# A change to a kernel

A Trainium2 kernel in Tile. Each change is traced through the code before it is run; then its result is given, and at the end why.

## The inputs

From the reference program:

~~~python
kernel_name = 'mk_perceiver_d2_seqx_r4_8e91da'
~~~

The reference program's inputs, by name, type and shape:

~~~text
x: float32 [32, 64, 256]
ctx_1024: float32 [32, 1601, 256]
mask_BxS2_ik0: int32 [32, 1601]
L0_xattn_wq: float32 [256, 256]
L0_xattn_bq: float32 [256]
L0_xattn_wk: float32 [256, 256]
L0_xattn_bk: float32 [256]
L0_xattn_wv: float32 [256, 256]
L0_xattn_bv: float32 [256]
L0_xattn_wo: float32 [256, 256]
L0_xattn_bo: float32 [256]
L0_attn_basis_q: float32 [32, 256]
L0_attn_phase_q: float32 [256, 32]
L0_attn_amp_q: float32 [256, 32]
L0_attn_basis_k: float32 [32, 256]
L0_attn_phase_k: float32 [256, 32]
L0_attn_amp_k: float32 [256, 32]
L0_attn_basis_v: float32 [32, 256]
L0_attn_phase_v: float32 [256, 32]
L0_attn_amp_v: float32 [256, 32]
L0_attn_basis_o: float32 [32, 256]
L0_attn_phase_o: float32 [256, 32]
L0_attn_amp_o: float32 [256, 32]
L0_ffn_Wg: float32 [256, 1]
L0_ffn_Wq: float32 [256, 256]
L0_ffn_Wk: float32 [256, 256]
L0_ffn_Wv: float32 [256, 256]
L0_ffn_Wo: float32 [256, 256]
L1_xattn_q_w: float32 [256, 256]
L1_xattn_q_b: float32 [256]
L1_xattn_k_w: float32 [256, 256]
L1_xattn_k_b: float32 [256]
L1_xattn_v_w: float32 [256, 256]
L1_xattn_v_b: float32 [256]
L1_attn_ln_gamma: float32 [256]
L1_attn_ln_beta: float32 [256]
L1_attn_w_qkv: float32 [256, 3072]
L1_attn_w_out: float32 [1024, 256]
L1_attn_log_temp: float32 [1]
L1_ffn_Wq: float32 [256, 512]
L1_ffn_bq: float32 [512]
L1_ffn_bn_gamma: float32 [64]
L1_ffn_bn_beta: float32 [64]
L1_ffn_sub_key0: float32 [32, 32]
L1_ffn_sub_key1: float32 [32, 32]
L1_ffn_expert_down: float32 [256, 256]
L1_ffn_expert_up: float32 [256, 256]
~~~

## The kernel

This version passes the check below. Parts that the changes do not touch are left out, as marked.

~~~python
import math
from contextlib import ExitStack
import concourse.bass as bass
import concourse.tile as tile
from concourse import bass_isa, mybir
from concourse._compat import with_exitstack
from concourse.masks import make_identity
F32 = mybir.dt.float32
F32R = mybir.dt.float32r
BF16 = mybir.dt.bfloat16
I32 = mybir.dt.int32
AF = mybir.ActivationFunctionType
ALU = mybir.AluOpType
AX = mybir.AxisListType
PSUM = bass.MemoryType.PSUM
DRAM = bass.MemoryType.DRAM
P = 128
NB, NQ, D = 32, 64, 256
NT = NB * NQ // P
NTOK = NB * NQ
NG = NB // 4
NK = 1601
NCH = (NK + P - 1) // P
NKP = NCH * P
NKE = NK + 1
KEYGROUPS = [(0, 3), (3, 3), (6, 3), (9, 2), (11, 2)]
KG = 3 * P
NATGROUPS = [(0, 401), (401, 400), (801, 400), (1201, 400)]
PARTS = (0, 0, 0, 1, 1, 2)
QPARTS = (0, 1, 2, 0, 1, 0)
NH = 32
INNER = 1024
MAGIC = 12582912.0
NEG = -1.0e30
class Kernel:
    def __init__(self, ctx, tc, ins, out):
# ... lines 37 to 39 left out
        self.const = ctx.enter_context(tc.tile_pool(name="const", bufs=1))
        self.X = self.const.tile([P, NT, D], F32, tag="X", name="X")
        self.ident = self.const.tile([P, P], F32, tag="ident", name="ident")
        make_identity(nc, self.ident)
        self.identb = self.const.tile([P, P], BF16, tag="identb", name="identb")
        nc.vector.tensor_copy(self.identb, self.ident)
        self.mhalf = self.const.tile([P, NT], F32, tag="mhalf", name="mhalf")
        nc.gpsimd.memset(self.mhalf, -0.5)
        self.sc = ctx.enter_context(tc.tile_pool(name="sa1_sc", bufs=1))
        keep = ctx.enter_context(tc.tile_pool(name="keep", bufs=1, space=DRAM))
        self.hd = keep.tile([P, NT, D], F32, tag="hd", name="hd")
        self.wid = keep.tile([2, P, 3 * INNER], BF16, tag="wid", name="wid")
        self.wod = keep.tile([P, 8, D], BF16, tag="wod", name="wod")
        self.mh = self.const.tile([P, NT], F32, tag="mh", name="mh")
    def evac(self, dst, src):
        self.flip ^= 1
        if self.flip:
            self.nc.scalar.copy(dst, src)
        else:
            self.nc.vector.tensor_copy(dst, src)
    def load_natural(self, dst, src):
        self.nc.sync.dma_start(dst, src.rearrange("(n p) m -> p n m", p=P))
    def load_cols(self, pool, src, n, name):
        t = pool.tile([P, n], F32, tag=name, name=name)
        with self.nc.allow_non_contiguous_dma(reason="a bias, once"):
            self.nc.sync.dma_start(t, src.rearrange("(n p) -> p n", p=P))
        return t
    def load_row(self, pool, src, n, name):
        t = pool.tile([P, n], F32, tag=name, name=name)
        self.nc.sync.dma_start(t, src.unsqueeze(0).to_broadcast([P, n]))
        return t
    def load_weight(self, pool, name):
        w = pool.tile([P, 2, D], F32, tag=name, name=name)
        self.load_natural(w, self.ins[name])
        return w
    def load_weight_T(self, pool, ps, name):
        raw = pool.tile([P, 2, D], F32, tag="wraw", name=f"raw_{name}", bufs=2)
        self.load_natural(raw, self.ins[name])
        w = pool.tile([P, 2, D], F32, tag=name, name=name)
        for ic in range(2):
            tp = ps.tile([P, 512], F32, tag="mm", name=f"tp_{name}_{ic}")
            for oc in range(2):
                self.nc.tensor.transpose(
                    tp[:, oc * P : (oc + 1) * P], raw[:, oc, ic * P : (ic + 1) * P], self.ident
                )
            self.evac(w[:, ic, :], tp[:, :D])
        return w
    def inv_sqrt(self, pool, var, eps, name):
        nc = self.nc
        shape = list(var.shape)
        v = pool.tile(shape, F32, tag="isq_v", name=f"{name}_v")
        y = pool.tile(shape, F32, tag="isq_y", name=f"{name}_y")
        t = pool.tile(shape, F32, tag="isq_t", name=f"{name}_t")
# ... lines 93 to 100 left out
    def norm_stats(self, pool, src, name):
        nc = self.nc
        st = pool.tile([P, NT, 6], F32, tag="ln_st", name=f"{name}_st")
        mv = pool.tile([P, NT, 2], F32, tag="ln_mv", name=f"{name}_mv")
        for t in range(NT):
            nc.vector.bn_stats(st[:, t, :], src[:, t, :])
            nc.vector.bn_aggr(mv[:, t, :], st[:, t, :])
        return mv, self.inv_sqrt(pool, mv[:, :, 1], 1e-5, name)
    def layernorm_T(self, pool, ps, dst, name):
        nc = self.nc
        mv, rstd = self.norm_stats(pool, self.X, name)
        for g in range(4):
            xn = pool.tile([P, 4, D], F32, tag="ln_xn", name=f"{name}_xn{g}", bufs=2)
# ... lines 114 to 119 left out
            for cc in range(2):
                tp = ps.tile([P, 512], F32, tag="mm", name=f"{name}_tp{g}_{cc}")
# ... lines 122 to 126 left out
    def project(self, ps, w, xT, col, n, name):
        t = ps.tile([P, 512], F32, tag="mm", name=name)
        for cc in range(2):
            self.nc.tensor.matmul(
                t[:, :n], w[:, cc, col : col + P], xT[:, cc, :], start=(cc == 0), stop=(cc == 1)
            )
        return t
    def rsqrt(self, pool, var, eps, name):
        nc = self.nc
        shape = list(var.shape)
        v = pool.tile(shape, F32, tag="rq_v", name=f"{name}_v")
        y = pool.tile(shape, F32, tag="rq_y", name=f"{name}_y")
        t = pool.tile(shape, F32, tag="rq_t", name=f"{name}_t")
# ... lines 140 to 146 left out
    def split_fp32r(self, pool, src, name, tag):
        nc = self.nc
        hi = pool.tile(list(src.shape), F32R, tag=f"{tag}_hi", name=f"{name}_hi")
        lo = pool.tile(list(src.shape), F32R, tag=f"{tag}_lo", name=f"{name}_lo")
        nc.vector.tensor_copy(hi, src)
        nc.vector.tensor_tensor(lo, src, hi.bitcast(F32), ALU.subtract)
        return hi, lo
    def cosine(self, pool, dst, ph, name, tags):
# ... lines 155 to 159 left out
        n = pool.tile(shape, F32, tag=tags[0], name=f"{name}_n")
        r = pool.tile(shape, F32, tag=tags[1], name=f"{name}_r")
# ... lines 162 to 169 left out
    WNAMES = (
# ... lines 171 to 173 left out
    def load_x(self, t, n):
        xin = self.ins["x"].rearrange("b q d -> (b q) d").rearrange("(t p) d -> p t d", p=P)
        self.nc.sync.dma_start(self.X[:, t : t + n, :], xin[:, t : t + n, :])
    def biases(self, wp, n, which):
        b = self.WNAMES[n][3]
        got = []
        for x in which:
            full = self.ins[b % x if n else b + x]
            if x == "v":
                got.append(self.load_row(wp, full, D, f"b{x}{n}"))
            else:
                got.append(self.load_cols(wp, full, 2, f"b{x}{n}"))
        return got
    def stream_setup(self, wp, bg, bank):
# ... lines 188 to 193 left out
        self.wT = wp.tile([P, D], F32, tag="wT", name="wT")
        self.woT = wp.tile([NH, D], F32, tag="woT", name="woT")
        self.basT = wp.tile([P, 2, P], F32, tag="basT", name="basT")
        ph = bg.tile([P, 2, 4 * NH], F32, tag="kz", name="ph")
        am = bg.tile([P, 2, 4 * NH], F32, tag="pT", name="am")
        bas = bg.tile([P, D], F32, tag="kT", name="bas")
# ... lines 200 to 207 left out
        self.own = wp.tile([P, 8], F32, tag="own", name="own")
# ... lines 209 to 211 left out
        self.blk = wp.tile([P, P], F32, tag="blk", name="blk")
# ... lines 213 to 215 left out
        self.blkb = wp.tile([P, P], BF16, tag="blkb", name="blkb")
        nc.vector.tensor_copy(self.blkb, self.blk)
        yield
        self.eye = wp.tile([P, NQ], F32, tag="eye", name="eye")
        nc.vector.tensor_tensor(self.eye, self.ident[:, :64], self.ident[:, 64:], ALU.add)
        tri = bg.tile([P, P], F32, tag="oT", name="tri")
# ... lines 222 to 226 left out
        self.tri = wp.tile([P, NQ], F32, tag="tri", name="tri64")
# ... lines 228 to 230 left out
        self.v2 = wp.tile([P, 4, 8, 32], F32, tag="v2", name="v2")
        nc.gpsimd.memset(self.v2, 0.0)
        nc.gpsimd.memset(self.v2[:, :, :, 16:17], 1.0)
        w = bg.tile([P, 2, 4 * NH], F32, tag="e", name="w_holo")
# ... lines 235 to 239 left out
        for oc in range(2):
# ... lines 241 to 244 left out
        for oc in range(2):
# ... lines 246 to 258 left out
        for c0 in (0, half):
            n = min(half, NK - c0)
            mi = bg.tile([NB, half], I32, tag="kz", name=f"mi{c0}")
# ... lines 262 to 264 left out
            mf = bg.tile([NB, half], BF16, tag="pT", name=f"mf{c0}")
# ... lines 266 to 268 left out
    def temperature(self):
        nc, sc = self.nc, self.sc
        lt = sc.tile([P, 1], F32, tag="lt", name="sa1_lt")
# ... lines 272 to 276 left out
        tr = sc.tile([P, 1], F32, tag="tr", name="sa1_tr")
        tg = sc.tile([P, 1], F32, tag="tg", name="sa1_tg")
# ... lines 279 to 286 left out
    def affine_grids(self, bg):
        nc = self.nc
        self.gb = []
        for i, x in enumerate(("gamma", "beta")):
# ... lines 291 to 296 left out
            m = self.sc.tile([P, 1], F32, tag="gb_m", name=f"sa1_{x}_m")
# ... lines 298 to 300 left out
            t = bg.tile([P, D], F32, tag="sp", name=f"sa1_{x}_t")
# ... lines 302 to 306 left out
    def weight_pieces(self, which):
        if which == "L1_attn_w_qkv":
            return [
                (self.ins[which][i * P : (i + 1) * P, c : c + 256], self.wid[i, :, c : c + 256])
                for i in range(2) for c in range(0, 3 * INNER, 256)
            ]
        return [
            (
                self.ins[which][i * P : (i + 1) * P, :], self.wod[:, i, :]
            )
            for i in range(8)
        ]
    def weight_max(self, bg, which, got):
        nc = self.nc
        for i, (src, _) in enumerate(self.weight_pieces(which)):
            shape = [P] + list(src.shape)[1:]
            w = bg.tile(shape, F32, tag="sp", name=f"{which}_a{i}")
# ... lines 324 to 331 left out
    def weight_grid(self, which, got):
        m = self.all_max(self.sc, got, f"{which}_am")
        yield
        self.wscale[which] = self.grid(self.sc, m, f"{which}_g")
        yield
    def weight_round(self, bg, which):
        nc = self.nc
        for i, (src, dst) in enumerate(self.weight_pieces(which)):
            shape = [P] + list(src.shape)[1:]
            w = bg.tile(shape, F32, tag="sp", name=f"{which}_b{i}")
# ... lines 342 to 344 left out
            r = bg.tile(shape, BF16, tag="spr", name=f"{which}_r{i}")
# ... lines 346 to 350 left out
    def twice_normed(self, small, bg, t):
        nc = self.nc
        h = bg.tile([P, D], F32, tag="sp", name=f"sa1_h{t}")
        for i, src in enumerate((self.X[:, t, :], h)):
            name = f"sa1_n{i}_{t}"
            st = small.tile([P, 2, 6], F32, tag="st", name=f"{name}_st")
            mv = small.tile([P, 2, 2], F32, tag="mv", name=f"{name}_mv")
# ... lines 358 to 371 left out
    def stream(self):
        nc, tc, ins = self.nc, self.tc, self.ins
        with ExitStack() as ctx:
            def pool(tag, bufs=1, **kw):
                return ctx.enter_context(tc.tile_pool(name=f"st_{tag}", bufs=bufs, **kw))
# ... lines 377 to 389 left out
            ps_t = pool("pst", 2, space=PSUM)
            ps_m = pool("psm", 2, space=PSUM)
            ps_a = pool("psa", 1, space=PSUM)
            ctx.enter_context(tc.manual_schedule())
            self.rows = dram.tile([NB, 3, NKP], BF16, tag="rows", name="rows")
            self.wscale = {}
            acc = ps_a.tile([P, 8, NQ], F32, tag="acc", name="acc")
            nc.vector.memset(acc, 0.0)
            def layer(b):
                return b // NB
            def nrows(b):
                return (96, 98) if layer(b) == 0 else (97, 99)
            def bank(name):
                return ps_m.tile([P, 512], F32, tag="mm", name=name)
            def normed(g, name):
                x = self.X[:, 2 * g : 2 * g + 2, :]
                st = small.tile([P, 2, 6], F32, tag="st", name=f"{name}_st{g}")
                mv = small.tile([P, 2, 2], F32, tag="mv", name=f"{name}_mv{g}")
                for t in range(2):
                    nc.vector.bn_stats(st[:, t, :], x[:, t, :])
                    nc.vector.bn_aggr(mv[:, t, :], st[:, t, :])
                rstd = self.rsqrt(small, mv[:, :, 1], 1e-5, f"{name}_rs{g}")
                yield
                xn = bg.tile([P, 2, D], F32, tag="xn", name=f"{name}_xn{g}")
                for t in range(2):
                    nc.vector.tensor_scalar(
                        xn[:, t, :], x[:, t, :], mv[:, t, 0:1], rstd[:, t : t + 1],
                        ALU.subtract, ALU.mult,
                    )
                yield
                tp = bank(f"{name}_xt{g}")
                for cc in range(2):
                    for t in range(2):
                        nc.tensor.transpose(
                            tp[:, (2 * cc + t) * P : (2 * cc + t + 1) * P],
                            xn[:, t, cc * P : (cc + 1) * P], self.ident,
                        )
                xT = bg.tile([P, 2, 2 * P], F32, tag="xT", name=f"{name}_xT{g}")
                nc.scalar.copy(xT, tp.rearrange("p (c n) -> p c n", c=2))
                yield
                return xT
            def project(dst, w, xT, name):
                t = bank(name).rearrange("p (c n) -> p c n", c=2)
                for oc in range(2):
                    for cc in range(2):
                        nc.tensor.matmul(
                            t[:, oc, :], w[:, cc, oc * P : (oc + 1) * P], xT[:, cc, :],
                            start=(cc == 0), stop=(cc == 1),
                        )
                return t
            qsts = {}
            def queries(n, g):
                name = f"xa{n}"
                if g == 0 and n == 1:
                    self.load_natural(self.wq, ins[self.WNAMES[n][0]])
                xT = yield from normed(g, name)
                qp = project(None, self.wq, xT, f"{name}_qp{g}")
                qf = bg.tile([P, 2, 2 * P], F32, tag="qf", name=f"{name}_qf{g}")
                for oc in range(2):
                    nc.vector.tensor_scalar(
                        qf[:, oc, :], qp[:, oc, :], self.bq[n][:, oc : oc + 1],
                        0.25 if n else 1.0, ALU.add, ALU.mult,
                    )
                yield
                qs = bg.tile([P, 3, 2, 2 * P], BF16, tag="e", name=f"{name}_qs{g}")
                nc.vector.tensor_copy(qs[:, 0], qf)
                nc.gpsimd.tensor_tensor(qf, qf, qs[:, 0], ALU.subtract)
                yield
                nc.vector.tensor_copy(qs[:, 1], qf)
                nc.gpsimd.tensor_tensor(qs[:, 2], qf, qs[:, 1], ALU.subtract)
                yield
                qd = dq.tile([3, D, 2 * P], BF16, tag="qd", name=f"{name}_qd{g}")
                nc.sync.dma_start(qd.rearrange("s (c p) n -> p s c n", p=P), qs)
                yield
                yield
                q = kq.tile([P, 16, 2 * P], BF16, tag="qst", name=f"{name}_qst{g}")
                for s, part in enumerate(QPARTS):
                    nc.sync.dma_start(
                        q[16 * s : 16 * s + 16], qd[part].rearrange("(h d) n -> d h n", d=16)
                    )
                if n == 1:
                    nc.gpsimd.memset(q[96:97], 1.0)
                qsts[NG * n + g] = q
                yield
            def heads_out(raw, name, f=""):
# ... lines 475 to 480 left out
                rs = small.tile([P, 16], F32, tag="rs", name=f"{name}_rc")
                nc.vector.reciprocal(rs, tp[:, :, 16])
                o = bg.tile([P, 16, 16], F32, tag=f + "o", name=f"{name}_o")
# ... lines 484 to 488 left out
            def flipped(o, name, f=""):
                tp = bank(f"{name}_oT").rearrange("p (c n) -> p c n", n=P)
                for c in range(2):
                    nc.tensor.transpose(tp[:, c, :], o[:, c * P : (c + 1) * P], self.ident)
                oT = bg.tile([P, 2, P], F32, tag=f + "oT", name=f"{name}_oTs")
                nc.scalar.copy(oT, tp[:, :2, :])
                yield
                return oT
            def finish(n, t):
                name = f"xa{n}_{t}"
                raw = bg.tile([P, 8, NQ], F32, tag="fraw", name=f"{name}_raw")
# ... lines 500 to 518 left out
            def attention(g, name, qT, kT, mask, out):
                def own_keys(t, c):
                    kz = bg.tile([P, 2, 8, NQ], F32, tag="kz", name=f"{name}_kz{g}_{t}_{c}")
                    for b in range(2):
                        nc.gpsimd.tensor_tensor(
                            kz[:, b],
                            kT[:, c, (2 * t + b) * NQ : (2 * t + b + 1) * NQ]
                            .unsqueeze(1).to_broadcast([P, 8, NQ]),
                            self.own.unsqueeze(2).to_broadcast([P, 8, NQ]), ALU.mult,
                        )
                        yield
                    return kz
                for t in range(2):
                    e = bg.tile([P, 2, 8, NQ], F32, tag="e", name=f"{name}_e{g}_{t}")
                    kz = yield from own_keys(t, 0)
                    for c in range(2):
# ... lines 535 to 548 left out
                        mx = small.tile([P, 8], F32, tag="mx8", name=f"{name}_mx{g}_{t}_{c}")
# ... lines 550 to 558 left out
                    pT = bg.tile([P, 8, P], F32, tag="pT", name=f"{name}_pT{g}_{t}")
# ... lines 560 to 580 left out
                    raw = bg.tile([P, 8, NQ], F32, tag="kz", name=f"{name}_raw{g}_{t}")
# ... lines 582 to 601 left out
            def self0(g):
# ... lines 603 to 609 left out
                rT = bg.tile([3 * NH, 2 * P], F32, tag="oT", name=f"sa0_rT{g}")
# ... lines 611 to 618 left out
                qT = bg.tile([P, 2, 2 * P], F32, tag="qf", name=f"sa0_qT{g}")
# ... lines 620 to 627 left out
                kT = bg.tile([P, 2, 2 * P], F32, tag="kT", name=f"sa0_kT{g}")
# ... lines 629 to 632 left out
                def out(t, oT):
# ... lines 634 to 639 left out
                    ro = bg.tile([NH, P], F32, tag="ro", name=f"sa0_rs{g}_{t}")
# ... lines 641 to 648 left out
            def ffn0(g):
# ... lines 650 to 657 left out
                def two(tag):
                    return small.tile([P, 2], F32, tag=f"ff_{tag}", name=f"ff0_{tag}{g}")
                def wide(tag, dt=F32):
                    return bg.tile([P, 2, NQ], dt, tag=f"ff_{tag}", name=f"ff0_{tag}{g}")
# ... lines 662 to 704 left out
                qT = bg.tile([P, 2, 2 * P], F32, tag="qf", name=f"ff0_qT{g}")
# ... lines 706 to 708 left out
                kT = bg.tile([P, 2, 2 * P], F32, tag="kT", name=f"ff0_kT{g}")
# ... lines 710 to 714 left out
                def out(t, oT):
                    ao = bank(f"ff0_ao{g}_{t}")
                    for c in range(2):
                        nc.tensor.matmul(
                            ao[:, :D], oT[:, c, :], self.wff[3][:, c, :],
                            start=(c == 0), stop=(c == 1),
                        )
                    x = self.X[:, 2 * g + t, :]
                    nc.vector.scalar_tensor_tensor(
                        x, ao[:, :D], gsel[:, t : t + 1], x, ALU.mult, ALU.add
                    )
                    yield
                yield from attention(g, "ff0", qT, kT, mask, out)
            def load(b, g):
                c0, n = KEYGROUPS[g]
                raw = inp.tile([P, 2, KG], F32, tag="raw", name=f"raw{b}_{g}")
                nc.sync.dma_start(
                    raw[:, :, : n * P],
                    ins["ctx_1024"][b % NB, :, c0 * P : (c0 + n) * P].rearrange(
                        "(c p) n -> p c n", p=P
                    ),
                )
                return raw
            def split(b, g, raw):
                n = KEYGROUPS[g][1] * P
                hi = inp.tile([P, 2, KG], F32R, tag="chi", name=f"chi{b}_{g}")
                lo = inp.tile([P, 2, KG], F32R, tag="clo", name=f"clo{b}_{g}")
                nc.vector.tensor_copy(hi[:, :, :n], raw[:, :, :n])
                nc.gpsimd.tensor_tensor(
                    lo[:, :, :n], raw[:, :, :n], hi[:, :, :n].bitcast(F32), ALU.subtract
                )
                return hi, lo
            kds, vs, ksts = {}, {}, {}
            seq = [(b, g) for b in range(2 * NB) for g in range(len(KEYGROUPS))]
            def weight(n, x):
                raw = inp.tile([P, 2, D], F32, tag="raw", name=f"wraw{n}_{x}")
                self.load_natural(raw, ins[self.WNAMES[n][x]])
                return raw
            def cut(raw, n, x):
                return self.split_fp32r(wp, raw, f"w{n}_{x}", f"w{x}")
            def projections():
# ... lines 756 to 760 left out
                for i, (b, g) in enumerate(seq):
                    c0, n = KEYGROUPS[g]
                    k0 = c0 * P
                    m = min(n * P, NKE - k0)
                    if b % NB == 0 and g == 0:
                        parts[i + 1] = split(*seq[i + 1], raws.pop(i + 1))
                        if b == 0:
# ... lines 768 to 771 left out
                    if g == 0:
                        kds[b] = dkv.tile([3, D, NKP], BF16, tag="kd", name=f"kd{b}")
                        vs[b] = []
                    v = vp_.tile(
                        [P, n, 16, 17], F32, tag=f"v{g}", name=f"v{b}_{g}", bufs=3 if g < 2 else 2
                    )
                    nc.gpsimd.memset(v[:, :, :, 16:17], 1.0)
                    vs[b] += [v[:, i0] for i0 in range(n)]
                    if i + 2 < len(seq):
                        raws[i + 2] = load(*seq[i + 2])
                    if i + 1 < len(seq) and i + 1 in raws:
                        parts[i + 1] = split(*seq[i + 1], raws.pop(i + 1))
                    hi, lo = parts.pop(i)
                    ks = work.tile([P, 3, 2, KG], BF16, tag="ks", name=f"ks{b}_{g}")
                    r = work.tile([P, 2, KG], F32, tag="kr", name=f"kr{b}_{g}", bufs=1)
                    bias = self.bk[layer(b)]
                    for oc in range(2):
                        kp = ps_m.tile([P, 512], F32, tag="mm", name=f"kp{b}_{g}_{oc}")
                        o = slice(oc * P, (oc + 1) * P)
                        j = 0
                        for cc in range(2):
                            for w, x in ((0, hi), (0, lo), (1, hi)):
                                nc.tensor.matmul(
                                    kp[:, :m], wk[w][:, cc, o], x[:, cc, :m],
                                    start=(j == 0), stop=(j == 5),
                                )
                                j += 1
                        nc.scalar.activation(
                            ks[:, 0, oc, :m], kp[:, :m], AF.Identity, bias=bias[:, oc : oc + 1]
                        )
                        nc.vector.scalar_tensor_tensor(
                            r[:, oc, :m], kp[:, :m], bias[:, oc : oc + 1], ks[:, 0, oc, :m],
                            ALU.add, ALU.subtract,
                        )
# ... lines 806 to 814 left out
                    for i0 in range(0, n, 2):
                        two = min(2, n - i0)
                        vp = ps_m.tile([P, 2, D], F32, tag="mm", name=f"vp{b}_{g}_{i0}")
                        for i1 in range(two):
                            o = slice((i0 + i1) * P, (i0 + i1 + 1) * P)
                            j = 0
                            for cc in range(2):
                                for x, w in ((hi, 0), (hi, 1), (lo, 0)):
                                    nc.tensor.matmul(
                                        vp[:, i1, :], x[:, cc, o], wv[w][:, cc, :],
                                        start=(j == 0), stop=(j == 5),
                                    )
                                    j += 1
                        nc.scalar.copy(
                            v[:, i0 : i0 + two, :, :16],
                            vp[:, :two, :].rearrange("p c (h d) -> p c h d", d=16),
                        )
                        yield 6 * two * D
            PER_BATCH = sum(
                12 * max(min(n * P, NKE - c0 * P), P) + 6 * D * n for c0, n in KEYGROUPS
            )
            def fetch(u):
                b, q4 = divmod(u, 4)
                first, NA = (1, 98) if layer(b) == 0 else (0, 99)
                k = kp_.tile([P, 4, NKE], BF16, tag="kst", name=f"kst{u}")
                for s, part in enumerate(PARTS):
                    nc.sync.dma_start(
                        k[16 * s : 16 * s + 16, :, :NK],
                        kds[b][part, 64 * q4 : 64 * q4 + 64, :NK].rearrange(
                            "(h d) n -> d h n", d=16
                        ),
                    )
                nc.sync.dma_start(
                    k[96:NA, :, :NK],
                    self.rows[b % NB, first:, :NK].unsqueeze(1).to_broadcast([NA - 96, 4, NK]),
                )
                ksts[u] = k
            def tokens(u):
                b, q4 = divmod(u, 4)
                return qsts[b // 4], 4 * q4, slice((b % 4) * NQ, (b % 4 + 1) * NQ)
            def maxima(u):
                q, h0, tok = tokens(u)
                k = ksts[u]
                NR, NA = nrows(u // 4)
                mx = small.tile([P, 2, 4], F32, tag="mx", name=f"mx{u}")
                for p in range(2):
                    for g, (k0, n) in enumerate(NATGROUPS):
                        sp = ps_n.tile([P, 512], F32, tag="sp", name=f"sp{u}_{p}_{g}")
                        for j in range(2):
                            nc.tensor.matmul(
                                sp[64 * j : 64 * j + 64, :n], q[:NR, h0 + 2 * p + j, tok],
                                k[:NR, 2 * p + j, k0 : k0 + n], start=True, stop=True,
                            )
                        nc.vector.tensor_reduce(mx[:, p, g : g + 1], sp[:, :n], AX.X, ALU.max)
                        yield
                neg = small.tile([P, 2], F32, tag="neg", name=f"neg{u}")
                mm = small.tile([P, 2, 3], BF16, tag="mm", name=f"mm{u}")
                nc.gpsimd.memset(mm[:, :, 0:1], 1.0)
                nc.vector.tensor_reduce(neg, mx, AX.X, ALU.max, negate=True)
                nc.vector.tensor_copy(mm[:, :, 1], neg)
                nc.vector.tensor_tensor(mm[:, :, 2], neg, mm[:, :, 1], ALU.subtract)
                yield
                rp = ps_t.tile([P, 512], F32, tag="tp", name=f"rp{u}")
                for p in range(2):
                    nc.tensor.matmul(
                        rp[96:NA, p * P : (p + 1) * P], mm[:, p, 99 - NA :], self.identb,
                        start=True, stop=True,
                    )
                nc.scalar.copy(
                    q[96:NA, h0 : h0 + 4, tok],
                    rp[96:NA, : 2 * P].rearrange("p (h n) -> p h n", n=NQ),
                )
                yield
            def probabilities(u, i):
                q, h0, tok = tokens(u)
                k = ksts[u]
                NA = nrows(u // 4)[1]
                two = min(2, NCH - 2 * i)
                m = min(P, NK - 2 * i * P)
                sp = ps_t.tile([P, 2, 4, NQ], F32, tag="tp", name=f"tp{u}_{i}")
# ... lines 895 to 901 left out
                e = pt.tile([P, 2, 4, NQ], F32, tag="e", name=f"e{u}_{i}")
                nc.scalar.activation(e[:m, :two], sp[:m, :two], AF.Exp)
                return e
            def weighted(u, i, e):
                b, q4 = divmod(u, 4)
                slot = 2 * q4 + b % 2
                v = vs[b]
                for c in range(2 * i, min(2 * i + 2, NCH)):
                    m = min(P, NK - c * P)
                    for h in range(4):
                        nc.tensor.matmul(
                            acc[32 * h : 32 * h + 17, slot, :], v[c][:m, 4 * q4 + h, :],
                            e[:m, c - 2 * i, h, :], start=(c == 0), stop=(c == NCH - 1),
                        )
            NU = 2 * NB * 4
            proj = projections()
            made = [0]
            def keys_values(target):
                while made[0] < target * PER_BATCH:
                    got = next(proj, None)
                    if got is None:
                        return
                    made[0] += got
            ends, spare, groups, current = [], [], [], []
            def prepare():
                yield from self.affine_grids(bg)
                for which, n in (("L1_attn_w_qkv", 24), ("L1_attn_w_out", 8)):
                    got = self.sc.tile([P, n], F32, tag=f"wm{n}", name=f"{which}_m")
                    yield from self.weight_max(bg, which, got)
                    yield from self.weight_grid(which, got)
                    yield from self.weight_round(bg, which)
                yield from self.temperature()
            def end_step():
                for queue in (ends, spare):
                    while queue:
                        n, t, steps = queue[0]
                        if next(steps, True) is None:
                            return
                        queue.pop(0)
                        if n == 1:
                            spare.append((2, t, self.twice_normed(small, bg, t)))
                        elif n == 0 and t % 2 == 1:
                            g = t // 2
                            groups.append((128 + 16 * g - 2, self0(g)))
                            groups.append((128 + 16 * g - 1, ffn0(g)))
            def group_step():
                while current or groups:
                    if not current:
                        groups.sort(key=lambda x: x[0])
                        current.append(groups.pop(0)[1])
                    if next(current[0], True) is None:
                        return
                    current.pop()
# ... lines 955 to 957 left out
            self.wq = wp.tile([P, 2, D], F32, tag="wq", name="wq")
            self.load_natural(self.wq, ins[self.WNAMES[0][0]])
            self.bq, self.bk, self.bv = self.biases(wp, 0, "q"), self.biases(wp, 0, "k"), []
            ones = bg.tile([NB, NKP], BF16, tag="e", name="ones")
# ... lines 962 to 966 left out
            steps = queries(0, 0)
            while made[0] < PER_BATCH:
                next(steps, None)
                made[0] += next(proj)
            for _ in steps:
                pass
            fetch(0)
            fetch(1)
            LEAD = 1.5
            keys_values(1.3)
            for _ in maxima(0):
                pass
            keys_values(LEAD)
            groups.append((15, self.stream_setup(wp, bg, bank)))
            late = []
            for u in range(NU):
                b, q4 = divmod(u, 4)
                if u == 132:
                    spare.append((2, 0, prepare()))
                if u % 16 == 1 and u + 15 < NU:
                    groups.append((u + 15, queries(*divmod((u + 15) // 16, NG))))
                if 2 <= u + 2 < NU and u + 2 not in ksts:
                    fetch(u + 2)
                nat = maxima(u + 1) if u + 1 < NU else iter(())
                for i in range(4):
                    now = []
# ... lines 993 to 996 left out
                    for done in late:
                        weighted(*done)
                        if done[1] == 6 and done[0] % 8 == 7:
                            n, t = divmod(done[0] // 8, NT)
                            ends.append((n, t, finish(n, t)))
# ... lines 1002 to 1004 left out
                    group_step()
                    keys_values(LEAD + (4 * u + i + 1) / 16.0)
# ... lines 1007 to 1011 left out
            ends.append((1, NT - 1, finish(1, NT - 1)))
            while ends or spare:
                end_step()
            assert not groups and not current
    def all_max(self, pool, cols, name):
        nc = self.nc
        part = pool.tile([P, 1], F32, tag="am_part", name=f"{name}_part")
        got = pool.tile([P, 1], F32, tag=name, name=name)
        nc.vector.tensor_reduce(part, cols, AX.X, ALU.max)
        nc.gpsimd.partition_all_reduce(got, part, P, bass_isa.ReduceOp.max)
        return got
    def grid(self, pool, m, name):
        nc = self.nc
        m2 = pool.tile([P, 1], F32, tag="gr_m", name=f"{name}_m")
        f = pool.tile([P, 1], F32, tag="gr_f", name=f"{name}_f")
        c = pool.tile([P, 1], F32, tag="gr_c", name=f"{name}_c")
        s = pool.tile([P, 1], F32, tag=f"{name}_s", name=f"{name}_s")
        inv = pool.tile([P, 1], F32, tag=f"{name}_i", name=f"{name}_i")
# ... lines 1030 to 1033 left out
        for _ in range(3):
# ... lines 1035 to 1038 left out
    def times(self, pool, a, b, name):
        t = pool.tile([P, 1], F32, tag=name, name=name)
        self.nc.vector.tensor_tensor(t, a, b, ALU.mult)
        return t
    def below(self, pool, k, name):
        c = pool.tile([P, 1], F32, tag=name, name=name)
        self.nc.vector.tensor_scalar(c, k, 1.0, 0.5, ALU.min, ALU.mult)
        self.nc.vector.tensor_scalar(c, c, -0.5, None, ALU.add)
        return c
    def floor_ints(self, pool, dst, x, k, c, name):
        nc = self.nc
        t = pool.tile(list(x.shape), F32, tag="fi_t", name=f"{name}_t")
        nc.scalar.activation(t, x, AF.Identity, bias=c, scale=k)
        nc.vector.tensor_scalar(dst, t, MAGIC, MAGIC, ALU.add, ALU.subtract)
    def floor_to(self, pool, dst, x, factor, name):
        nc = self.nc
        shape = list(x.shape)
        t = pool.tile(shape, F32, tag="fl_t", name=f"{name}_t")
        r = pool.tile(shape, BF16, tag="fl_r", name=f"{name}_r")
        g = pool.tile(shape, BF16, tag="fl_g", name=f"{name}_g")
        nc.vector.tensor_scalar(t, x, factor, MAGIC, ALU.mult, ALU.add)
        nc.vector.tensor_scalar(r, t, MAGIC, 127.0, ALU.subtract, ALU.min)
        nc.vector.scalar_tensor_tensor(g, x, factor, r, ALU.mult, ALU.is_lt)
        nc.gpsimd.tensor_tensor(dst, r, g, ALU.subtract)
    def round_to(self, pool, dst, x, factor, name):
        nc = self.nc
        t = pool.tile(list(x.shape), F32, tag="rd_t", name=f"{name}_t", bufs=2)
        nc.vector.tensor_scalar(t, x, factor, MAGIC, ALU.mult, ALU.add)
        nc.vector.tensor_scalar(dst, t, MAGIC, 127.0, ALU.subtract, ALU.min)
    def exact_exp(self, pool, x, name):
        nc = self.nc
        n = pool.tile([P, 1], F32, tag="ex_n", name=f"{name}_n")
        r = pool.tile([P, 1], F32, tag="ex_r", name=f"{name}_r")
        p = pool.tile([P, 1], F32, tag="ex_p", name=f"{name}_p")
        e = pool.tile([P, 1], I32, tag="ex_e", name=f"{name}_e")
# ... lines 1074 to 1084 left out
    def l1_self(self):
        nc, tc, ins = self.nc, self.tc, self.ins
        INNER = 1024
        with ExitStack() as ctx:
            sc = self.sc
            temp = self.temp
            keep = ctx.enter_context(tc.tile_pool(name="sa1_keep", bufs=1))
            wout = keep.tile([P, 8, D], BF16, tag="wout", name="sa1_wout")
            v2 = keep.tile([P, NB, 512], BF16, tag="v2", name="sa1_v2")
            rz = keep.tile([P, NT, 2, 8], F32, tag="rz", name="sa1_rz")
            negb = keep.tile([P, P], BF16, tag="negb", name="sa1_negb")
            nc.vector.tensor_scalar(negb, self.ident, -1.0, None, ALU.mult)
            late = ctx.enter_context(ExitStack())
            with ExitStack() as qk:
                with ExitStack() as hw:
                    hwp = hw.enter_context(tc.tile_pool(name="sa1_hw", bufs=1, side="right"))
                    hT = hwp.tile([P, 2, NTOK], BF16, tag="hT", name="sa1_hT")
                    wi = hwp.tile([P, 2, 3 * INNER], BF16, tag="wi", name="sa1_wi")
                    s_h, s_w, s_o = self.l1_grids(sc, hT, wi, wout)
                    qkp = qk.enter_context(tc.tile_pool(name="sa1_qk", bufs=1))
                    qT = qkp.tile([P, 8, NTOK], BF16, tag="qT", name="sa1_qT")
                    kT = qkp.tile([P, 8, NTOK], BF16, tag="kT", name="sa1_kT")
                    fl = hw.enter_context(tc.tile_pool(name="sa1_fl", bufs=3, side="right"))
                    ps = hw.enter_context(tc.tile_pool(name="sa1_ps", bufs=4, space=PSUM))
                    def qkv_T(oc, g, name):
                        t = ps.tile([P, 2, 512], F32, tag="mm", name=name)
                        for cc in range(2):
                            for i in range(2):
                                n = (2 * g + i) * 512
                                nc.tensor.matmul(
                                    t[:, i, :], wi[:, cc, oc * P : (oc + 1) * P],
                                    hT[:, cc, n : n + 512], start=(cc == 0), stop=(cc == 1),
                                )
                        return t
                    mx = sc.tile([P, 48], F32, tag="mxq", name="sa1_mxq")
# ... lines 1120 to 1139 left out
                    for b2 in range(NB // 2):
                        t = ps.tile([P, 2, 512], F32, tag="mm", name=f"sa1_v{b2}")
# ... lines 1142 to 1155 left out
                ep = late.enter_context(tc.tile_pool(name="sa1_e", bufs=1, side="right"))
                e = ep.tile([P, NT, 2, 8, NQ], F32, tag="e", name="sa1_e")
                fl = qk.enter_context(tc.tile_pool(name="sa1_fl2", bufs=2))
                ps = qk.enter_context(tc.tile_pool(name="sa1_ps2", bufs=4, space=PSUM))
                def dots(t, name):
                    d = ps.tile([P, 2, 8, NQ], F32, tag="mm", name=name)
                    for j in range(2):
                        r = slice(64 * j, 64 * j + 64)
                        for p in range(8):
                            for b2 in range(2):
                                n = (2 * t + b2) * NQ
                                nc.tensor.matmul(
                                    d[64 * b2 : 64 * b2 + 64, j, p, :], qT[r, p, n : n + NQ],
                                    kT[r, p, n : n + NQ], start=True, stop=True,
                                )
                    return d
                mx = sc.tile([P, NT], F32, tag="mxd", name="sa1_mxd")
# ... lines 1173 to 1183 left out
                for t in range(NT):
                    d = dots(t, f"sa1_dq{t}").rearrange("p j a k -> p (j a) k")
                    y = fl.tile([P, 16, NQ], F32, tag="y", name=f"sa1_y{t}")
                    r = fl.tile([P, 16, NQ], BF16, tag="r", name=f"sa1_r{t}")
                    g = fl.tile([P, 16, NQ], BF16, tag="g", name=f"sa1_g{t}")
                    f = fl.tile([P, 16, NQ], BF16, tag="f", name=f"sa1_f{t}")
                    top = fl.tile([P, 16], F32, tag="top", name=f"sa1_top{t}")
# ... lines 1191 to 1207 left out
            fl = ctx.enter_context(tc.tile_pool(name="sa1_fl3", bufs=2))
            mx = sc.tile([P, NT], F32, tag="mxo", name="sa1_mxo")
            with tc.tile_pool(name="sa1_pst", bufs=2, space=PSUM) as ps_t, tc.tile_pool(
                name="sa1_pso", bufs=2, space=PSUM
            ) as ps_o:
                for t in range(NT):
                    et = e[:, t].rearrange("p j a k -> p (j a) k")
                    x_ = fl.tile([P, 16, NQ], F32, tag="x", name=f"sa1_x{t}")
# ... lines 1216 to 1221 left out
                    r = fl.tile([P, 2, 4, P], BF16, tag="r", name=f"sa1_ra{t}")
                    g = fl.tile([P, 2, 4, P], BF16, tag="g", name=f"sa1_ga{t}")
# ... lines 1224 to 1228 left out
                    tp = ps_t.tile([P, 2, 4, P], F32, tag="tp", name=f"sa1_tp{t}")
# ... lines 1230 to 1238 left out
                    aT = fl.tile([P, 2, 4, P], BF16, tag="aT", name=f"sa1_aT{t}")
                    nc.scalar.copy(aT, tp)
                    ox = ps_o.tile([P, 2, 4, P], F32, tag="ox", name=f"sa1_ox{t}")
# ... lines 1242 to 1265 left out
            fop = ctx.enter_context(tc.tile_pool(name="sa1_fo", bufs=1))
            fo = fop.tile([P, NT, D], F32, tag="fo", name="sa1_fo")
            mf = sc.tile([P, NT // 2], F32, tag="mxf", name="sa1_mxf")
            with tc.tile_pool(name="sa1_psf", bufs=4, space=PSUM) as ps:
                for t2 in range(NT // 2):
                    fp = ps.tile([P, 2, D], F32, tag="mm", name=f"sa1_fp{t2}")
                    for i in range(2):
                        t = 2 * t2 + i
                        oi = fl.tile([P, 8, P], BF16, tag="oi", name=f"sa1_oi{t}")
# ... lines 1275 to 1293 left out
            for g in range(4):
                f = fl.tile([P, 4, D], BF16, tag="ff", name=f"sa1_ff{g}")
# ... lines 1296 to 1298 left out
    def l1_grids(self, sc, hT, wi, wout):
        nc, tc = self.nc, self.tc
        with ExitStack() as ctx:
            pool = ctx.enter_context(tc.tile_pool(name="sa1_g", bufs=1))
            fl = ctx.enter_context(tc.tile_pool(name="sa1_gf", bufs=2))
            ps = ctx.enter_context(tc.tile_pool(name="sa1_gps", bufs=4, space=PSUM))
            h = pool.tile([P, NT, D], F32, tag="h", name="sa1_h")
# ... lines 1306 to 1311 left out
            for g in range(8):
                hi = fl.tile([P, 2, D], BF16, tag="hi", name=f"sa1_hi{g}")
                self.floor_to(fl, hi, h[:, 2 * g : 2 * g + 2, :], i_h, f"sa1_fh{g}")
                for cc in range(2):
                    tp = ps.tile([P, 2, P], BF16, tag="tpb", name=f"sa1_ht{g}_{cc}")
# ... lines 1317 to 1325 left out
    def l1_ffn(self):
        nc, tc, ins = self.nc, self.tc, self.ins
        NE, NKEY, PAD = 256, 32, 36
        SENT, HIT = -1.0e30, 1.0e30
        with ExitStack() as ctx:
            one = ctx.enter_context(tc.tile_pool(name="pk_one", bufs=1))
            hT = one.tile([P, 2, NTOK], F32, tag="hT", name="pk_hT")
            qT = one.tile([P, 4, NTOK], F32, tag="qT", name="pk_qT")
            G = one.tile([P, NT, NE], F32, tag="G", name="pk_G")
            kbd = one.tile([P, P], F32, tag="kbd", name="pk_kbd")
            grp = one.tile([P, 4], F32, tag="grp", name="pk_grp")
            up = one.tile([P, 2, D], F32, tag="up", name="pk_up")
            self.load_natural(up, ins["L1_ffn_expert_up"])
            n2 = one.tile([P, NT, 16], F32, tag="n2", name="pk_n2")
# ... lines 1340 to 1342 left out
            with tc.tile_pool(name="pk_p", bufs=1) as pool, tc.tile_pool(
                name="pk_ps", bufs=4, space=PSUM
            ) as ps:
                wq = pool.tile([P, 2, 512], F32, tag="wq", name="pk_wq")
                self.load_natural(wq, ins["L1_ffn_Wq"])
                bq = self.load_cols(pool, ins["L1_ffn_bq"], 4, "pk_bq")
                gam = pool.tile([P, 1], F32, tag="gam", name="pk_gam")
                bet = pool.tile([P, 1], F32, tag="bet", name="pk_bet")
# ... lines 1351 to 1354 left out
                sk = pool.tile([P, NKEY], F32, tag="sk", name="pk_sk")
                for i in range(4):
                    nc.sync.dma_start(sk[32 * i : 32 * i + 32], ins[f"L1_ffn_sub_key{i % 2}"])
                sq = pool.tile([P, NKEY], F32, tag="sq", name="pk_sq")
                kn = pool.tile([P, 1], F32, tag="kn", name="pk_kn")
# ... lines 1360 to 1365 left out
                ks = pool.tile([P, 4, NKEY], F32, tag="ks", name="pk_ks")
                for i in range(4):
                    nc.vector.tensor_scalar(ks[:, i, :], sk, grp[:, i : i + 1], None, ALU.mult)
                tp = ps.tile([P, 512], F32, tag="mm", name="pk_kt")
# ... lines 1370 to 1372 left out
                st = pool.tile([P, 4, 4, 6], F32, tag="st", name="pk_st")
# ... lines 1374 to 1381 left out
                mv = pool.tile([P, 4, 2], F32, tag="mv", name="pk_mv")
                for c in range(4):
                    nc.vector.bn_aggr(mv[:, c, :], st[:, c].rearrange("p a b -> p (a b)"))
                av = pool.tile([P, 2, 64], F32, tag="av", name="pk_av")
# ... lines 1386 to 1391 left out
                t1 = pool.tile([P, 1], F32, tag="t1", name="pk_t1")
                mean = pool.tile([P, 1], F32, tag="mean", name="pk_mean")
                nc.vector.tensor_reduce(t1, mv[:, :, 0], AX.X, ALU.add)
                mp = ps.tile([P, 512], F32, tag="mm", name="pk_mp")
                nc.tensor.matmul(mp[:, :1], avf, t1, start=True, stop=True)
                nc.vector.tensor_copy(mean, mp[:, :1])
                dm = pool.tile([P, 4], F32, tag="dm", name="pk_dm")
# ... lines 1399 to 1402 left out
                vp = ps.tile([P, 512], F32, tag="mm", name="pk_vp")
                nc.tensor.matmul(vp[:, :1], avf, t1, start=True, stop=True)
                var = pool.tile([P, 1], F32, tag="var", name="pk_var")
# ... lines 1406 to 1408 left out
                for tg in range(4):
                    sl = slice(tg * 512, (tg + 1) * 512)
                    np_ = ps.tile([P, 4, 4, 4], F32, tag="mm", name=f"pk_np{tg}")
                    for c in range(4):
# ... lines 1413 to 1415 left out
                        q2 = pool.tile([P, 512], F32, tag="q2", name=f"pk_q2{tg}_{c}", bufs=2)
# ... lines 1417 to 1429 left out
                for t in range(NT):
                    gp = ps.tile([P, 512], F32, tag="mm", name=f"pk_gp{t}")
# ... lines 1432 to 1437 left out
            work = ctx.enter_context(tc.tile_pool(name="pk_w", bufs=2))
            ps_s = ctx.enter_context(tc.tile_pool(name="pk_pss", bufs=2, space=PSUM))
            ps_t = ctx.enter_context(tc.tile_pool(name="pk_pst", bufs=2, space=PSUM))
            ps_o = ctx.enter_context(tc.tile_pool(name="pk_pso", bufs=2, space=PSUM))
            outv = self.out.rearrange("b q d -> (b q) d").rearrange("(t p) d -> t p d", p=P)
            for t in range(NT):
                sp = ps_s.tile([P, 16, NKEY], F32, tag="sp", name=f"pk_sp{t}")
# ... lines 1445 to 1449 left out
                s = work.tile([P, 16, PAD], F32, tag="s", name=f"pk_s{t}")
# ... lines 1451 to 1455 left out
                m8 = work.tile([P, 16, 8], F32, tag="m8", name=f"pk_m8{t}")
# ... lines 1457 to 1459 left out
                hit = work.tile([P, 16, PAD], F32, tag="hit", name=f"pk_hit{t}")
                for g in range(16):
                    nc.vector.match_replace(hit[:, g, :], m8[:, g, :], s[:, g, :], HIT)
                w = work.tile([P, 16, NKEY], F32, tag="w", name=f"pk_wt{t}")
# ... lines 1464 to 1467 left out
                z = work.tile([P, 16], F32, tag="z", name=f"pk_z{t}")
# ... lines 1469 to 1473 left out
                pr = work.tile([P, 8, 8, NKEY], F32, tag="pr", name=f"pk_pr{t}")
# ... lines 1475 to 1479 left out
                we = work.tile([P, NE], F32, tag="we", name=f"pk_we{t}")
# ... lines 1481 to 1483 left out
                rest = work.tile([P, 1], F32, tag="rest", name=f"pk_rest{t}")
# ... lines 1485 to 1489 left out
                tp = ps_t.tile([P, 2, P], F32, tag="tp", name=f"pk_tp{t}")
                for ec in range(2):
                    nc.tensor.transpose(tp[:, ec, :], we[:, ec * P : (ec + 1) * P], self.ident)
                aT = work.tile([P, 2, P], F32, tag="aT", name=f"pk_aT{t}")
                nc.scalar.copy(aT, tp)
                op = ps_o.tile([P, 512], F32, tag="op", name=f"pk_op{t}")
# ... lines 1496 to 1499 left out
                y = work.tile([P, D], F32, tag="y", name=f"pk_y{t}")
                nc.vector.tensor_tensor(y, op[:, :D], self.X[:, t, :], ALU.add)
                nc.sync.dma_start(outv[t], y)
    def run(self):
        self.stream()
        self.l1_self()
        self.l1_ffn()
@with_exitstack
def kernel_body(ctx: ExitStack, tc: tile.TileContext, ins: dict, out: bass.AP):
    Kernel(ctx, tc, ins, out).run()
def kernel(**inputs):
# ... lines 1511 to 1515 left out
    for name, value in inputs.items():
# ... lines 1517 to 1523 left out
        ins[name] = nc.dram_tensor(
            f"in_{name}_dram", a.shape, mybir.dt.from_np(a.dtype), kind="ExternalInput"
        ).ap()
    out = nc.dram_tensor("out_0_dram", (NB, NQ, D), F32, kind="ExternalOutput").ap()
# ... lines 1528 to 1532 left out
~~~

## The check

Each version is built for the chip and then run in the instruction-level simulator with its race detector on. The run must end, and the outputs must be finite and agree with the reference within bounds. A version can fail by a data race, a semaphore race, a deadlock, NaN or inf, wrong values, a read of memory that it has not written, or a refusal by the build. The simulator fills memory that was never written with NaN and refuses most reads of bytes that still belong to an earlier tile. Tile gives a tile its slot at its first write; tiles of one tag take their slots in the order in which the code first writes them, while other ready work may be reordered; a deadlock over slots is found when the kernel is built.

## Change 1, to the kernel above

~~~diff
--- before.py
+++ after.py
@@ -399,7 +399,9 @@
                 return b // NB
             def nrows(b):
                 return (96, 98) if layer(b) == 0 else (97, 99)
+            banks = [0]
             def bank(name):
+                banks[0] += 1
                 return ps_m.tile([P, 512], F32, tag="mm", name=name)
             def normed(g, name):
                 x = self.X[:, 2 * g : 2 * g + 2, :]
@@ -786,7 +788,7 @@
                     r = work.tile([P, 2, KG], F32, tag="kr", name=f"kr{b}_{g}", bufs=1)
                     bias = self.bk[layer(b)]
                     for oc in range(2):
-                        kp = ps_m.tile([P, 512], F32, tag="mm", name=f"kp{b}_{g}_{oc}")
+                        kp = bank(f"kp{b}_{g}_{oc}")
                         o = slice(oc * P, (oc + 1) * P)
                         j = 0
                         for cc in range(2):
@@ -814,7 +816,7 @@
                     )
                     for i0 in range(0, n, 2):
                         two = min(2, n - i0)
-                        vp = ps_m.tile([P, 2, D], F32, tag="mm", name=f"vp{b}_{g}_{i0}")
+                        vp = bank(f"vp{b}_{g}_{i0}").rearrange("p (i d) -> p i d", i=2)
                         for i1 in range(two):
                             o = slice((i0 + i1) * P, (i0 + i1 + 1) * P)
                             j = 0
@@ -916,8 +918,10 @@
             NU = 2 * NB * 4
             proj = projections()
             made = [0]
-            def keys_values(target):
-                while made[0] < target * PER_BATCH:
+            def keys_values(target, slack=0.0):
+                while made[0] < target * PER_BATCH and (
+                    banks[0] < 2 or made[0] < (target - slack) * PER_BATCH
+                ):
                     got = next(proj, None)
                     if got is None:
                         return
@@ -1002,8 +1006,9 @@
                             next(ends[-1][2])
                     late = now
                     next(nat, None)
+                    banks[0] = 0
                     group_step()
-                    keys_values(LEAD + (4 * u + i + 1) / 16.0)
+                    keys_values(LEAD + (4 * u + i + 1) / 16.0, 0.15)
                     end_step()
                 for _ in nat:
                     pass
~~~

### Trace

1. The hunks, in order.
 - A counter `banks = [0]` is added, and `bank(name)` increments it. It still returns a `[P, 512]` F32 tile of tag `mm` in `ps_m`.
 - `kp` is now `bank(...)`, same shape, pool and tag.
 - `vp` is now `bank(...).rearrange("p (i d) -> p i d", i=2)`, formerly `[P, 2, D]`.
 - `keys_values` gains `slack`: it may stop below the target once two banks were drawn.
 - The main loop sets `banks[0] = 0` before `group_step()` and passes slack 0.15.

2. Scope of the names. `banks` and `bank` are set in `stream` before the generators run. `projections` and `keys_values` are nested in the same method, so their closures see both. `banks[0] += 1` mutates a list and needs no `nonlocal`. This closes.

3. Shape of `vp`. 512 F32 are 2048 bytes, one PSUM bank, and `[P, 2, 256]` F32 is also 2048 bytes. The rearrange gives element (i, d) at column 256*i + d, as the old tile had it. The matmul writes `vp[:, i1, :]`, 256 columns, and the copy reads `vp[:, :two, :]`. With `two` = 1 only the first 256 columns are written and read. The Trainium skill's PSUM page allows 512 fp32 columns in one bank, so the operand is legal, and `project` in this kernel uses the same kind of view.

4. Could a start flag of the second `vp` half harm the first? Its `start=(j == 0)` clears bits of the whole bank, but the first half's group has already had j = 5. The clear touches bits and not data, per the PSUM page. The order is unchanged, so this closes.

5. Tag slots. `ps_m` has bufs 2 and tag `mm`, as before, so footprint and rotation are unchanged. What moves is which group or projection tile comes next. Could a new interleaving hold a slot across another generator's allocations? In the printed paths a bank is drawn and read out before the yield: `tp` is copied to `xT`; `kp` is read by the activation and the `scalar_tensor_tensor`; `vp` is copied before `yield 6 * two * D`. `queries` draws `qp` and reads it before its yield. The old schedule also gave no fixed alternation between generators. No hold appears in the printed lines.

6. The real change is how far projections may lag. PER_BATCH: groups 0 to 2 give 12*384 + 6*256*3 = 9216 each, 27648; group 3 gives 3072 + 3072 = 6144; group 4 has m = 1602 - 1408 = 194, so 2328 + 3072 = 5400. The sum is 39192. One substep raises the target by 39192/16 = 2449.5, and the slack 0.15 is 5878.8.

7. The setup calls `keys_values(1.3)` and `keys_values(LEAD)` pass slack 0.0. Then `banks[0] < 2 or made < target` adds nothing to the first test, so the old behaviour stands. Batch 0 is complete before `fetch(0)`.

8. Question: can `fetch(u + 2)` read a `kds[b]` not yet fully projected? For u + 2 = 4b the fetch runs at the top of u = 4b - 2. The last call before it is i = 3 of u = 4b - 3, with target 1.5 + (16b - 8)/16 = b + 1. Formerly `made` was then at least (b + 1) batches, exactly what batch b needs. With slack, the condition alone guarantees only b + 0.85. So the worst-case bound would allow part of group 4 to be missing, and the read would be of unwritten DRAM. The actual counts must be followed.

9. Banks drawn per call. Each projection piece draws one bank: 10 `kp` and 8 `vp` per batch, 18 in 16 substeps, about 1.125 per substep. If the group step drew none, up to two pieces may run. If it drew one, one piece runs. If it drew two, none runs until the lag exceeds 5878.8.

10. The end of a batch, in units still to do. The printed `vp` yields are 3072 for two chunks; the `kp` yield stands in lines 806 to 814, left out, but its total per group follows from PER_BATCH. Taking one yield per `oc`, the remainders are 8472, 5400, 4236, 3072, 0. The targets leave 9798, 7348.5 (i = 0), 4899 (i = 1), 2449.5 (i = 2), 0 (i = 3).
 - Caught up at i = 1, the remainder is 4236.
 - At i = 2 with no group bank, two pieces give 0, one substep early.
 - At i = 2 with one group bank, one piece gives 3072; at i = 3 one more gives 0, if the group drew at most one bank.
 - At i = 2 with two group banks the remainder stays 4236; at i = 3 with none, two pieces give 0.
 So a single busy substep is recovered. From the caught-up state at i = 1, a shortfall needs three or more group banks in the last two substeps; or a long earlier run of bank-drawing steps could bring one.

11. Do group steps draw that many? `group_step` advances one generator by one yield. `queries` draws one bank in `normed` and one in `project`, among more than eight yields. `own_keys` yields twice per call with no bank. `out` in `ffn0` draws one. `heads_out` and `flipped` show one each. `finish` runs in `end_step`, after `keys_values`, and its banks are wiped by the reset. The rest of `attention`, `self0`, `ffn0` and `stream_setup` is left out, so their banks per yield are unknown. On the printed lines the draw is 0 or 1 per step, with many zeros, and a zero step allows two pieces, above the needed 1.125.

12. Middle trip: u = 61, b = 16, fetch at u = 62. With steps of 0 or 1 bank, the caught-up state at i = 1 leads to 0 at i = 3 by step 10. Last trip: b = 63, u = 249, the same arithmetic. `next(proj, None)` ends the work cleanly.

13. `vs[b]`: `weighted` for u = 4b starts two substep-blocks after the fetch, when the target is b + 1.5 and the slack leaves b + 1.35. All chunks of batch b exist, so this closes. A later fetch of the same batch is also later than the first and no stricter.

14. Write after read on the v slots: falling behind only delays new tiles, so slots are claimed later than before. That direction relaxes the slot demand.

15. Weighing. No shape, bank or operand is made illegal. The riskiest new access is the `kds[b]` read in `fetch(4b)`, whose guaranteed margin is gone. What closes it on the printed lines is `banks[0] < 2` with the reset before `group_step()`, which lets projections catch up before i = 3. Unseen multi-bank yields could break it, and the failure would then be a read of unwritten DRAM. The forecast is a pass, with that doubt.

Verdict before the run: it passes the check (chance of passing: 57 in 100).

### Result

The version produced NaN or inf.

~~~text
NonfiniteError: kd28_28827 has 12352 nan elements, 12.054965646470956%
~~~

## Trying a fix

Step 8 found it: `kd28` is read by `fetch(112)` before group 4 is written. The percentage implies 64*1601 elements; 12352 is 64*193, keys 1408 to 1600. The repair tried here drops the slack at the last `keys_values` call before each batch's first fetch, `u % 4 == 1`, `i == 3`.

~~~diff
--- before.py
+++ after.py
@@ -1009,5 +1009,6 @@
                     banks[0] = 0
                     group_step()
-                    keys_values(LEAD + (4 * u + i + 1) / 16.0, 0.15)
+                    due = u % 4 == 1 and i == 3
+                    keys_values(LEAD + (4 * u + i + 1) / 16.0, 0.0 if due else 0.15)
                     end_step()
                 for _ in nat:
~~~

At u = 4b - 3, i = 3 the target is exactly b + 1 batches, and without slack the loop ends only once batch b is projected. Elsewhere the lag stays allowed, and progress never exceeds the first version's. The new risk is several pieces in a row at that call, all drawing from the two `mm` slots; each piece reads out its bank, so a deadlock is unlikely. A fault after batch 28 could still be hidden. Chance of passing: 90 in 100.

The patched version passed the check.

The run confirms that dropping the slack at one deadline call per later batch is enough; batch 0 is completed in the setup. The patched version was not run on a chip. The patch cures the fault and gives up the slack in one of sixteen substeps. Another place, untested, is the value 0.15: a slack below 3072/39192, about 0.078, cannot leave group 4's last piece undone at that call. Both this bound and the patch's argument take the yields of one batch to add up to `PER_BATCH`; the key yields stand in lines 806 to 814, which are left out.

## Why change 1 failed

The rule comes from the code: program order decides what `fetch` finds, and Tile cannot make a read wait for a write traced after it. Before the change, the unslackened target at u = 4b - 3, i = 3 protected the read, with no margin to spare. A chip would be harmed too: by the code it would use whatever the DRAM bytes of `kd28` held as keys (not run).

The trace in hindsight. Step 8 found the fault: "the condition alone guarantees only b + 0.85". Steps 10 to 12 then closed it on an assumed draw, "0 or 1 per step, with many zeros", and on "Caught up at i = 1", which nothing enforces.

Step 9's own figures speak against this. A batch needs 18 pieces in 16 substeps, and a one-bank group step permits one piece while the lag is within the slack, so a run of such steps can accumulate lag. For instance, a remainder of 8472 at i = 1 is within the slack (8472 - 4899 = 3573). One piece each at i = 2 and i = 3 then leaves 5400 and, with step 10's assumed yield per `oc`, 4236, with the key work of group 4 unfinished. The real draws before `fetch(112)` depend on left-out lines, so this shows a permitted path and not the recorded one. So "needs three or more group banks in the last two substeps" covers only the caught-up state. Step 10 rightly added "or a long earlier run of bank-drawing steps", and steps 11 and 12 set that case aside without a bound.

Printed code showed a 5878.8 allowance above group 4's 5400, and no check before `fetch`. Step 15 saw the lost margin and still forecast a pass. Step 13 holds; later fetches of a batch also have margin, since u + 2 = 4b + 1 follows a floor of b + 1.1.

To carry over. When a change lets a producer generator lag behind its target, compare the worst permitted lag with the margin at the first consumer's place in program order, and require a bound there rather than a typical catch-up rate.
